# A change to a kernel

A Trainium2 kernel in raw Bass. Each change is traced through the code before it is run; then its result is given, and at the end why.

## The inputs

From the reference program:

~~~python
kernel_name = 'mk_vit_tower_cls_d1_tok_img256_r4_22a362'
~~~

The reference program's inputs, by name, type and shape:

~~~text
x: float32 [4, 64, 64, 64]
cls_tok: float32 [1, 1, 64]
L0_tok_conv1_w: float32 [16, 64]
L0_tok_conv1_b: float32 [16]
L0_tok_bn_gamma: float32 [16]
L0_tok_bn_beta: float32 [16]
L0_tok_bn_mean: float32 [16]
L0_tok_bn_var: float32 [16]
L0_tok_conv2_w: float32 [9, 16]
L0_tok_conv2_b: float32 [9]
L0_attn_fwd_log_real: float32 [64]
L0_attn_fwd_imag: float32 [64]
L0_attn_fwd_log_Delta: float32 [64]
L0_attn_fwd_B_real: float32 [64, 64]
L0_attn_fwd_B_imag: float32 [64, 64]
L0_attn_fwd_C_real: float32 [64, 64]
L0_attn_fwd_C_imag: float32 [64, 64]
L0_attn_fwd_D: float32 [64]
L0_attn_bwd_log_real: float32 [64]
L0_attn_bwd_imag: float32 [64]
L0_attn_bwd_log_Delta: float32 [64]
L0_attn_bwd_B_real: float32 [64, 64]
L0_attn_bwd_B_imag: float32 [64, 64]
L0_attn_bwd_C_real: float32 [64, 64]
L0_attn_bwd_C_imag: float32 [64, 64]
L0_attn_bwd_D: float32 [64]
L0_ffn_W1: float32 [64, 256]
L0_ffn_b1: float32 [256]
L0_ffn_Wg: float32 [256, 8]
L0_ffn_bg: float32 [8]
L0_ffn_Wd: float32 [8, 256, 64]
L0_ffn_bd: float32 [8, 64]
~~~

## The kernel

This version passes the check below. Parts that the changes do not touch are left out, as marked.

~~~python
import math
from contextlib import ExitStack
import numpy as np
import concourse.bass as bass
from concourse import mybir
ALU = mybir.AluOpType
ACT = mybir.ActivationFunctionType
AX = mybir.AxisListType
F32 = mybir.dt.float32
F32R = mybir.dt.float32r
B, C, HW = 4, 64, 64
CR, TAPS = 16, 9
F = HW
NS = 64
HID, EX = 256, 8
PAIRS = C * HW // 2
CH = 512
# ... lines 18 to 25 left out
class Tower:
    def __init__(self, nc, ctx, arrays, out):
# ... lines 28 to 32 left out
        def sb(name, shape, dt=F32):
            return ctx.enter_context(nc.sbuf_tensor(name, shape, dt))
# ... lines 35 to 49 left out
    def add_scan(self, nc, ctx):
        def sb(name, shape, dt=F32):
            return ctx.enter_context(nc.sbuf_tensor(name, shape, dt))
        self.uC = sb("uC", [128, B])
        self.decay = sb("decay", [128, 2])
        self.tab = sb("tab", [128, 2, 2, QUADS])
        self.LV = [sb(f"LV{n}", [128, 11, 128], F32R) for n in range(2)]
        self.N = [sb(f"N{n}", [128, 2, 2, 5, F], F32R) for n in range(2)]
        self.KI = [sb(f"KI{n}", [128, 2, 2, 2, F], F32R) for n in range(2)]
    def add_norm(self, nc, ctx):
        self.nc, self.at = nc, nc.sbuf_base
        ctx.enter_context(nc.sbuf_tensor("room", [128, 4 * PAIRS * 2], F32))
        self.u = [nc.alloc_sbuf_tensor_at(f"u{n}", [128, B, 2, QUADS], F32R, offset=self.at + 16 * PAIRS * n) for n in range(2)]
    def piece(self, name, value, b, first, shape, dt):
        return self.nc.alloc_sbuf_tensor_at(name, shape, dt, offset=self.at + 16 * PAIRS * value + 4 * PAIRS * b + 4 * first)
class Matrices:
    def __init__(self, nc, ctx):
        def sb(name, shape):
            return ctx.enter_context(nc.sbuf_tensor("m_" + name, shape, F32))
        self.ysc = sb("ysc", [3 * 2 * CR, 8])
        self.raw = sb("raw", [128, 4, 2])
        self.Bm = sb("Bm", [128, 2, 2, F])
        self.S = sb("S", [128, 40, 2])
        self.turn = sb("turn", [128, 10, 2, 2])
        self.M = sb("M", [128, 2, 2, 6, F])
        self.M0 = sb("M0", [128, 2, 2, F])
        self.by_re = sb("by_re", [128, 2, F])
# ... lines 77 to 82 stand in the diff
        def view(name, shape, dt):
            at[0] += 4 * math.prod(shape[1:])
            return nc.alloc_sbuf_tensor_at("m_" + name, shape, dt, offset=at[0] - 4 * math.prod(shape[1:]))
        self.img = view("img", [128, 2, PROW], F32)
        self.conv1L = view("conv1L", [128, 3, 2 * CR], F32)
        self.conv2L = view("conv2L", [YROWS, TAPS, 128], F32R)
        self.half = view("half", [128, 2, 2, QUADS // 2], F32)
class Rows:
    ITEMS = NCH + 1
    TPI = 2 * TILES
    NH = 6
    def __init__(self, nc, ctx, g):
        def sem(name):
            return ctx.enter_context(nc.semaphore("ex_" + name))
# ... lines 97 to 134 left out
    def rest(self, i, bank):
        P, n = self.rows(i), 128 * self.columns(i)
        self.nc.scalar.copy(self.hs[i % self.NH][0:P, 0:self.groups(i), :].rearrange("p t f -> p (t f)"),
                            bank[0:P, 0:n]).then_inc(self.rested, 1)
    def minus_sum(self, v, i):
# ... lines 140 to 143 left out
        self.nc.vector.tensor_reduce(self.stat[i % 2][0:P, 0, 0:T], self.hs[i % self.NH][0:P, 0:T, :], AX.X, ALU.add,
                                     negate=True).then_inc(self.summed, 1)
    def squares(self, act, i):
# ... lines 147 to 152 left out
        for t in range(self.groups(i)):
            last = self.nc.scalar.activation(self.xn[i % 3][0:P, t, :], self.hs[i % self.NH][0:P, t, :], ACT.Square, scale=float(F),
# ... lines 155 to 157 left out
    def factor(self, pool, i):
        gp, newton = self.nc.gpsimd, self.newton
# ... lines 160 to 164 left out
        gp.tensor_scalar(var, self.stat[i % 2][0:P, 1, 0:T], 1.0 / F ** 3, LN_EPS, ALU.mult, ALU.add).then_inc(newton, 1)
        pool.wait_ge(newton, 5 * i + 1)
        gp.tensor_tensor(guess, var, self.half[0:P, 0:T], ALU.pow).then_inc(newton, 1)
        pool.wait_ge(newton, 5 * i + 2)
        gp.tensor_tensor(corr, guess, guess, ALU.mult).then_inc(newton, 1)
        pool.wait_ge(newton, 5 * i + 3)
        gp.tensor_tensor(corr, corr, var, ALU.mult).then_inc(newton, 1)
        pool.wait_ge(newton, 5 * i + 4)
        gp.tensor_scalar(corr, corr, -0.5, 1.5, ALU.mult, ALU.add).then_inc(newton, 1)
        pool.wait_ge(newton, 5 * i + 5)
        gp.tensor_tensor(out, guess, corr, ALU.mult).then_inc(self.factored, 1)
    def normalise(self, act, i):
        act.wait_ge(self.factored, i + 1)
        P = self.rows(i)
        for t in range(self.groups(i)):
            last = self.nc.scalar.activation(self.xn[i % 3][0:P, t, :], self.hs[i % self.NH][0:P, t, :], ACT.Copy,
                                             scale=self.fac[i % 4][0:P, 3, t:t + 1])
# ... lines 182 to 190 left out
    def high(self, act, i, bank):
# ... lines 192 to 194 left out
        self.nc.scalar.copy(self.u[i % 2][0][:, 0:self.cols(i)], bank[:, 0:self.cols(i)]).then_inc(self.u_high, 1)
    def low(self, v, i, bank):
        v.wait_ge(self.u_high, i + 1)
        c = slice(0, self.cols(i))
        self.nc.vector.tensor_tensor(self.u[i % 2][1][:, c], bank[:, c], self.u[i % 2][0][:, c], ALU.subtract).then_inc(self.u_made, 1)
# ... lines 200 to 216 left out
    def part(self, v, i, h, par, low, whole, high):
        v.wait_ge(self.gelued, 4 * i + 2 * h + par + 1)
        self.nc.vector.tensor_tensor(low, whole, high, ALU.subtract).then_inc(self.parted, 1)
# ... lines 220 to 233 left out
def setup(nc, g, m):
    with ExitStack() as ctx:
        def sb(name, shape, dt=F32):
            return ctx.enter_context(nc.sbuf_tensor("s0_" + name, shape, dt))
        def ps(name, shape):
            return ctx.enter_context(nc.psum_tensor("p0_" + name, shape, F32))
        def sem(name):
            return ctx.enter_context(nc.semaphore("s0_" + name))
        rows = sb("rows", [8, 2, NS])
        Cin = sb("Cin", [F, 2, 3, NS])
        sgn = sb("sgn", [128, 1])
        w1o = sb("w1o", [CR, C])
        wk = sb("wk", [TAPS, CR + 1])
        w1d = sb("w1d", [CR, 2, C])
        wkd = sb("wkd", [TAPS, YROWS])
        bn5 = sb("bn5", [CR, 5])
        spread6 = sb("spread6", [CR, 6, CR])
        w2 = sb("w2", [YROWS, TAPS])
        w2p = sb("w2p", [YROWS, 2, TAPS], F32R)
        w2s = sb("w2s", [YROWS, TAPS])
        own = sb("own", [YROWS, 2])
        pC = ps("C", [128, 4, F])
        pS = ps("S", [128, 4, 2])
        pA = ps("A", [128, CR])
        pB = ps("B", [YROWS, TAPS])
        pN = ps("N", [3 * 2 * CR, 5])
        img_in = sem("img_in")
        ssm_in = sem("ssm_in")
        c_in = sem("c_in")
        conv_in = sem("conv_in")
        pool_const = sem("pool_const")
        dve = sem("dve")
# ... lines 266 to 272 stand in the diff
        with nc.Block() as block:
            vec = nc.vector
            steps = [0]
            def count(name):
                consts[name] = steps[0]
            @block.vector
            def _(v):
                def link(ins):
                    steps[0] += 1
                    ins.then_inc(dve, 1)
                    v.wait_ge(dve, steps[0])
                def tt(o, a, b, op):
                    link(vec.tensor_tensor(o, a, b, op))
                def ts(o, a, s1, s2, op0, op1=ALU.bypass):
                    link(vec.tensor_scalar(o, a, s1, s2, op0, op1) if s2 is not None
                         else vec.tensor_scalar(o, a, s1, None, op0))
                def stt(o, a, s, b, op0, op1):
                    link(vec.scalar_tensor_tensor(out=o, in0=a, scalar=s, in1=b, op0=op0, op1=op1))
                def copy(o, a):
                    link(vec.tensor_copy(o, a))
                def fill(o, c):
# ... lines 294 to 299 stand in the diff
                v.wait_ge(pool_const, 2)
                copy(spread6[:], g.ident[0:CR, 0:CR].unsqueeze(1).broadcast_to([CR, 6, CR]))
                link(vec.tensor_reduce(own[0:96], g.ident[0:96, 0:96].rearrange("p (r i o) -> p i r o", r=3, i=2),
                                       AX.XY, ALU.add))
                copy(g.center[:], g.ident[:])
                for h in range(2):
                    s = slice(64 * h, 64 * h + 64)
                    ts(g.center[s, s], g.ident[s, s], -1.0 / F, None, ALU.add)
                v.wait_ge(conv_in, 16 * 8)
                copy(w1d[:], w1o[:].unsqueeze(1).broadcast_to([CR, 2, C]))
                copy(wkd[:, 0:6 * CR].rearrange("k (r o) -> k r o", r=6), wk[:, 0:CR].unsqueeze(1).broadcast_to([TAPS, 6, CR]))
                copy(wkd[:, 6 * CR:], wk[:, CR:].broadcast_to([TAPS, 2]))
                count("conv_laid")
                v.wait_ge(ssm_in, 16 * 8)
                copy(rows[:, 1, :], rows[:, 0, :])
                count("ssm_laid")
                v.wait_ge(w_spread, 1)
                copy(m.ysc[:, 0:5], pN[:])
                cb, ga, be, mu, va = (m.ysc[:, n:n + 1] for n in range(5))
                ts(m.ysc[:, 5:6], va, BN_EPS, None, ALU.add)
                count("bnvar")
                copy(w2[:], pB[:])
                for b2 in range(2):
                    r = slice(C * b2, C * b2 + C)
                    copy(m.conv1L[r, :, CR * b2:CR * b2 + CR], pA[r, :].unsqueeze(1).broadcast_to([C, 3, CR]))
                copy(w2p[:, 0, :], w2[:])
                tt(w2p[:, 1, :], w2[:], w2p[:, 0, :], ALU.subtract)
                copy(w2s[:], w2p[:, 0, :])
                copy(w2s[32:64], w2p[32:64, 1, :])
                b2 = slice(3 * 2 * CR, YROWS)
                ts(w2s[b2], w2p[b2, 0, :], g.ident[b2, 96:97], None, ALU.mult)
                stt(w2s[b2], w2p[b2, 1, :], g.ident[b2, 97:98], w2s[b2], ALU.mult, ALU.add)
                for i in range(2):
                    ts(m.conv2L[:, :, C * i:C * i + C], w2s[:].unsqueeze(2).broadcast_to([YROWS, TAPS, C]),
                       own[:, i:i + 1], None, ALU.mult)
                v.wait_ge(sined, 1)
                link(vec.reciprocal(m.ysc[:, 7:8], m.ysc[:, 6:7]))
                tt(m.ysc[:, 6:7], ga, m.ysc[:, 7:8], ALU.mult)
                tt(m.ysc[:, 7:8], cb, mu, ALU.subtract)
                stt(m.ysc[:, 7:8], m.ysc[:, 7:8], m.ysc[:, 6:7], be, ALU.mult, ALU.add)
                s = lambda n: S[:, n, :]
                v.wait_ge(ssm_turned, 1)
                copy(raw[:], pS[:])
                count("raw")
                imag = raw[:, 1, :]
                v.wait_ge(exped, 2)
                stt(s(2), s(0), -1.0, s(1), ALU.mult, ALU.mult)
                count("ad")
                tt(s(3), imag, s(1), ALU.mult)
                magic = 1.5 * 2.0 ** 23
                ts(s(5), s(3), 1.0 / (2 * np.pi), magic, ALU.mult, ALU.add)
                ts(s(6), s(5), -magic, None, ALU.add)
                p1 = 6.28125
                p2 = float(np.float32(2 * np.pi - p1))
                p3 = float(2 * np.pi - p1 - p2)
                stt(s(7), s(6), -p1, s(3), ALU.mult, ALU.add)
                stt(s(7), s(6), -p2, s(7), ALU.mult, ALU.add)
                stt(s(7), s(6), -p3, s(7), ALU.mult, ALU.add)
                edge = float(np.nextafter(np.float32(np.pi), np.float32(0)))
                ts(s(7), s(7), edge, -edge, ALU.min, ALU.max)
                count("angle")
                ts(s(13), s(0), -1.0, None, ALU.mult)
                tt(s(14), s(13), s(13), ALU.mult)
                tt(s(15), imag, imag, ALU.mult)
# ... lines 364 to 410 stand in the diff
                pool.wait_ge(pool_const, 1)
                nc.gpsimd.affine_select(out=g.ident[:], in_=g.ident[:], compare_op=ALU.not_equal, fill=1.0,
                                        base=0, pattern=[[-1, 128]], channel_multiplier=1).then_inc(pool_const, 1)
                nc.gpsimd.iota(g.rank[:], pattern=[[-1, EX]], base=EX, channel_multiplier=0,
                               allow_small_or_imprecise_dtypes=True)
                nc.gpsimd.memset(g.hC[:], 0.0)
                nc.gpsimd.memset(g.bgc[:], 0.0)
                nc.gpsimd.memset(g.bd8[:], 0.0)
# ... lines 419 to 424 stand in the diff
                for n, at in enumerate((0, 1, 2, 7)):
                    for d in range(2):
                        act.dma_start(rows[2 * n + d:2 * n + d + 1, 0, :], dirs[d][at].rearrange("(a p) -> a p", a=1)).then_inc(ssm_in, 16)
                act.wait_ge(dve, consts["bnvar"])
                nc.scalar.activation(m.ysc[:, 6:7], m.ysc[:, 5:6], ACT.Sqrt).then_inc(sined, 1)
                act.wait_ge(dve, consts["raw"])
                nc.scalar.activation(S[:, 0, :], raw[:, 0, :], ACT.Exp).then_inc(exped, 1)
                nc.scalar.activation(S[:, 1, :], raw[:, 2, :], ACT.Exp).then_inc(exped, 1)
                act.wait_ge(dve, consts["ad"])
                nc.scalar.activation(S[:, 4, :], S[:, 2, :], ACT.Exp).then_inc(exped, 1)
# ... lines 435 to 440 stand in the diff
                pe.wait_ge(dve, consts["conv_laid"])
                nc.tensor.transpose(pA[:], w1d[:].rearrange("o b c -> o (b c)"), g.ident[0:CR, 0:CR])
                nc.tensor.transpose(pB[:], wkd[:], g.ident[0:TAPS, 0:TAPS])
                nc.tensor.matmul(pN[:], spread6[:].rearrange("o r p -> o (r p)"), bn5[:], start=True, stop=True).then_inc(w_spread, 1)
# ... lines 445 to 451 stand in the diff
                last.then_inc(c_turned, 1)
def slot_m(d, e):
    return 4 - e if d == FWD else e
def slot_n(d, k):
    return k if d == FWD else 4 - k
def state_matrices(nc, pool, g, m, sem):
    S, turn, M = m.S, m.turn, m.M
    step = sem("step")
    gp, steps = nc.gpsimd, [0]
    def link(ins):
        steps[0] += 1
        ins.then_inc(step, 1)
        pool.wait_ge(step, steps[0])
    def tt(o, a, b, op):
        link(gp.tensor_tensor(o, a, b, op))
    def ts(o, a, s1, s2=None, op0=ALU.mult, op1=ALU.bypass):
        link(gp.tensor_scalar(o, a, s1, s2, op0, op1) if s2 is not None else gp.tensor_scalar(o, a, s1, None, op0))
    def square(to, z):
        s = lambda n: S[:, n, :]
        gp.tensor_tensor(s(32), z[:, 0, :], z[:, 1, :], ALU.mult)
        tt(S[:, 30:32, :], z, z, ALU.mult)
        gp.tensor_tensor(s(33), s(30), s(31), ALU.subtract)
        gp.tensor_scalar(s(35), s(32), 2.0, None, ALU.mult)
        tt(s(34), s(30), s(31), ALU.add)
# ... lines 476 to 481 stand in the diff
    square(turn[:, 0], S[:, 22:24, :])
    for k in range(9):
        square(turn[:, k + 1], turn[:, k])
    link(gp.memset(g.tab[:, :, 0, 0:1], 1.0))
    link(gp.memset(g.tab[:, :, 1, 0:1], 0.0))
    for k in range(QUADS.bit_length() - 1):
        n = 2 ** k
        for d in range(2):
            t, half = g.tab[:, d, :, 0:n], [m.half[:, i, :, 0:n] for i in range(2)]
            gp.tensor_scalar(half[0], t, turn[:, k, 0, d:d + 1], None, ALU.mult)
            ts(half[1], t, turn[:, k, 1, d:d + 1])
            gp.tensor_tensor(g.tab[:, d, 0, n:2 * n], half[0][:, 0], half[1][:, 1], ALU.subtract)
            tt(g.tab[:, d, 1, n:2 * n], half[0][:, 1], half[1][:, 0], ALU.add)
    turned, kept = m.by_im, m.by_re
    def times(o, a, re, im, sign):
        gp.tensor_scalar(turned[:], a, im, None, ALU.mult)
        ts(kept[:], a, re)
        gp.tensor_tensor(o[:, 0], kept[:, 0], turned[:, 1], ALU.subtract if sign > 0 else ALU.add)
        tt(o[:, 1], kept[:, 1], turned[:, 0], ALU.add if sign > 0 else ALU.subtract)
    pool.wait_ge(m.b_in, 16 * 8)
    for d in range(2):
        ts(m.Bm[64:128, d, 1, :], m.Bm[64:128, d, 1, :], -1.0)
    for d in range(2):
        col = lambda n: S[:, n, d:d + 1]
# ... lines 506 to 509 left out
        gp.tensor_copy(m.M0[:, d], at(0)[:, 0:1].broadcast_to([128, 2, F]))
        at = lambda k: m.N[:, :, d, slot_n(d, k), :]
# ... lines 512 to 514 left out
def load_rest(sp, g, m):
    for d, (_, _, _, Br, Bi, _, _, _) in enumerate((g.ssm_f, g.ssm_b)):
        sp.dma_start(m.Bm[0:64, d, 0, :], Br).then_inc(m.b_in, 16)
        sp.dma_start(m.Bm[64:128, d, 0, :], Bi).then_inc(m.b_in, 16)
        sp.dma_start(m.Bm[0:64, d, 1, :], Bi).then_inc(m.b_in, 16)
        sp.dma_start(m.Bm[64:128, d, 1, :], Br).then_inc(m.b_in, 16)
    for par in range(2):
        sp.dma_start(g.W1d[F * par:F * par + F, :], g.W1).then_inc(m.ffn_in, 16)
    sp.dma_start(g.hC[0:F, 0:1], g.cls_tok.rearrange("a b f -> f (a b)")).then_inc(m.ffn_in, 16)
    sp.dma_start(g.b1c[:], g.b1.rearrange("(h p) -> p h", p=128), allow_slow_non_contiguous=True).then_inc(m.ffn_in, 16)
    sp.dma_start(g.WgT[:], g.Wg.rearrange("(h p) e -> p h e", p=128)).then_inc(m.ffn_in, 16)
    for h in range(2):
        sp.dma_start(g.WdT[:, h], g.Wd[:, 128 * h:128 * h + 128, :].rearrange("e p f -> p e f")).then_inc(m.ffn_in, 16)
    for par in range(2):
        sp.dma_start(g.bgc[2 * EX * par:2 * EX * par + EX, :], g.bg.rearrange("(e a) -> e a", a=1)).then_inc(m.ffn_in, 16)
    for t in range(4 * TILES):
        sp.dma_start(g.bd8[EX * t:EX * t + EX, t % (2 * TILES), :], g.bd).then_inc(m.ffn_in, 16)
    sp.wait_ge(m.ffn_in, 16 * FFN_LOADS)
# ... lines 533 to 536 left out
def involution(nc, g, m):
    CPI = HW * HW // CH
    ROWS = CH // HW
    NW = 3
    PART_AT = 5
    with ExitStack() as ctx:
        def sem(name):
            return ctx.enter_context(nc.semaphore("inv_" + name))
        prod = ctx.enter_context(nc.sbuf_tensor("inv_prod", [128, TAPS, ROWS, HW], F32))
        yf = ctx.enter_context(nc.sbuf_tensor("inv_yf", [3 * 2 * CR, CH], F32))
        ysb = [ctx.enter_context(nc.sbuf_tensor(f"inv_ysb{n}", [YROWS, CH], F32R)) for n in range(2)]
        pY = ctx.enter_context(nc.psum_tensor("inv_pY", [3 * 2 * CR, CH], F32))
        pW = [ctx.enter_context(nc.psum_tensor(f"inv_pW{n}", [128, ROWS, HW], F32)) for n in range(NW)]
        pS = ctx.enter_context(nc.psum_tensor("inv_pS", [128, CH], F32))
        reduced = sem("reduced")
        relued = sem("relued")
        parted = sem("parted")
        weighed = sem("weighed")
        filtered = sem("filtered")
        added = sem("added")
        moved = sem("moved")
        onesrow = sem("onesrow")
        def tap(k):
            dh, dw = k // 3 - 1, k % 3 - 1
            lo, hi = max(0, -dw), HW - max(0, dw)
# ... lines 562 to 567 stand in the diff
                body(bp, 2 * k + 1, 1, (bp, 2 * k + 2))
                body(bp, 2 * k + 2, 0, (bp, 2 * k + 3))
            body(bp, CPI - 1, 1, (1, 0) if bp == 0 else None)
        with nc.Block() as block:
            @block.tensor
# ... lines 573 to 578 stand in the diff
                def weigh(bp, hc, u, k):
                    n = bp * CPI + hc
                    if k == 0:
                        pe.wait_ge(parted, n + 1)
                    if k >= NW or not starts(bp, hc):
                        pe.wait_ge(filtered, n * TAPS + k - NW + 1)
                    nc.tensor.matmul(pW[k % NW][:], m.conv2L[:, k, :], ysb[u][:], start=True, stop=True).then_inc(weighed, 1)
                def body(bp, hc, u, following):
                    n = bp * CPI + hc
# ... lines 588 to 593 stand in the diff
                        for j in range(4):
                            last = nc.tensor.matmul(pS[:, 128 * j:128 * j + 128], prod[:, k, 2 * j:2 * j + 2, :], g.ident[:],
# ... lines 596 to 605 stand in the diff
                for bp in range(2):
                    chunks(pe, bp, body)
            @block.scalar
            def _(act):
                act.wait_ge(onesrow, 1)
                def relu(bp, hc, u):
                    n = bp * CPI + hc
                    act.wait_ge(reduced, n + 1)
                    if not starts(bp, hc):
                        act.wait_ge(parted, n)
                    nc.scalar.activation(yf[:], pY[:], ACT.Relu, bias=m.ysc[:, 7:8], scale=m.ysc[:, 6:7])
                    if bp > 0 or not (isinstance(hc, int) and hc < 2):
                        act.wait_ge(weighed, (n - 1) * TAPS)
                    nc.scalar.activation(ysb[u][0:3 * 2 * CR, :], pY[:], ACT.Relu, bias=m.ysc[:, 7:8],
                                         scale=m.ysc[:, 6:7]).then_inc(relued, 1)
                def body(bp, hc, u, following):
                    n = bp * CPI + hc
                    if following:
                        relu(*following, 1 - u)
                    act.wait_ge(added, (n + 1) * TAPS)
                    src = pS[:].rearrange("p (j r b c) -> p r b c j", j=2, r=2, b=2)
                    dst = g.hT[:].rearrange("p b r (c j) -> p r b c j", c=C)
                    for r in range(2):
                        last = nc.scalar.copy(dst[:, r, 2 * bp:2 * bp + 2, :, bass.ds(2 * hc, 2)], src[:, r])
# ... lines 630 to 634 left out
            def _(v):
                for k in range(TAPS):
                    _, dw, lo, hi = tap(k)
                    if dw:
                        edge = prod[:, k, :, 0:1] if dw < 0 else prod[:, k, :, HW - 1:HW]
                        nc.vector.memset(edge, 0.0)
                for n in range(2):
                    last = nc.vector.memset(ysb[n][3 * 2 * CR:YROWS, :].bitcast(F32), 1.0)
                last.then_inc(onesrow, 1)
                def part(bp, hc, u):
                    v.wait_ge(relued, bp * CPI + hc + 1)
                    low = slice(2 * 2 * CR, 3 * 2 * CR)
                    nc.vector.tensor_tensor(ysb[u][low], yf[low], ysb[u][low], ALU.subtract).then_inc(parted, 1)
                def body(bp, hc, u, following):
                    n = bp * CPI + hc
                    for k in range(TAPS):
# ... lines 651 to 656 stand in the diff
                        rows = m.img[:, bp, bass.ds(hc * CH + (1 + dh) * HW, CH)].rearrange("p (r w) -> p r w", w=HW)
                        nc.vector.tensor_tensor(prod[:, k, :, lo:hi], pW[k % NW][:, :, lo:hi],
                                                rows[:, :, lo + dw:hi + dw], ALU.mult).then_inc(filtered, 1)
                part(0, 0, 0)
                for bp in range(2):
                    chunks(v, bp, body)
            @block.gpsimd
            def _(pool):
                state_matrices(nc, pool, g, m, sem)
            @block.sync
            def _(sp):
                load_rest(sp, g, m)
def norm_and_matrices(nc, g, m):
    ITEMS = NCH + 1
    TPI = 2 * TILES
    NC, NU = 3, 2
    with ExitStack() as ctx:
        def sem(name):
            return ctx.enter_context(nc.semaphore("nm_" + name))
        def sb(name, shape, dt=F32):
            return ctx.enter_context(nc.sbuf_tensor("nm_" + name, shape, dt))
        def ps(name, shape):
            return ctx.enter_context(nc.psum_tensor("nm_p" + name, shape, F32))
# ... lines 680 to 682 left out
        pC = [ps(f"C{n}", [128, CH]) for n in range(NC)]
# ... lines 684 to 712 left out
        with nc.Block() as block:
            @block.tensor
            def _(pe):
                def turn_in(i):
                    if i >= NC:
                        pe.wait_ge(normed, i - NC + 1)
                    for j in range(columns(i)):
                        src = g.hC[:] if is_cls(i) else hflat[:, i * CH + 128 * j:i * CH + 128 * j + 128]
                        last = nc.tensor.matmul(pC[i % NC][0:rows(i), 128 * j:128 * j + 128], src, g.center[:],
# ... lines 722 to 744 left out
                for k in range(ITEMS + 2):
# ... lines 746 to 749 left out
                    if k == 1:
                        for d in range(2):
                            first = 0 if d == FWD else 1
                            ins = nc.tensor.matmul(pK[:, d, :, :], m.M0[:, d, :, :], m.N[:, 0, d, first:first + 4, :],
# ... lines 754 to 760 left out
            def _(act):
                def squares(i):
# ... lines 763 to 766 left out
                    nc.scalar.activation(sq[i % 2][0:P, 0:T, :].rearrange("p t f -> p (t f)"), pC[i % NC][0:P, 0:F * T],
# ... lines 768 to 774 left out
                def high(i):
                    act.wait_ge(turned, i + 1)
                    if is_cls(i):
                        nc.scalar.copy(g.uC[:], pU[i % NU][:, 0:B]).then_inc(high_made, 1)
                        return
                    if by_pool(i):
                        if i >= 4:
                            act.wait_ge(low_by_pool, low_count(i - 4))
                        nc.scalar.copy(whole[i // 2 % 2][:], pU[i % NU][:])
                    nc.scalar.copy(uflat[0][:, span(i)], pU[i % NU][:]).then_inc(high_made, 1)
                for k in range(ITEMS + 2):
# ... lines 786 to 791 left out
                    if k == 4:
                        nc.scalar.copy(g.N[0][:], m.N[:]).then_inc(highs, 1)
                    if k in (6, 8, 14):
# ... lines 795 to 797 left out
                        nc.scalar.copy(g.LV[0][:, 4 * n:4 * n + c, :], pT[n % 2][:, 0:c, :]).then_inc(highs, 1)
            @block.vector
            def _(v):
                def scale(i):
# ... lines 802 to 805 left out
                    nc.vector.tensor_tensor(xn[i % 2][0:P, 0:T, :], pC[i % NC][0:P, 0:F * T].rearrange("p (t f) -> p t f", f=F),
# ... lines 807 to 813 left out
                def total_up(i):
# ... lines 815 to 818 left out
                    nc.vector.tensor_reduce(total[i % 2][0:P, 0:T], sq[i % 2][0:P, 0:T, :], AX.X, ALU.add).then_inc(summed, 1)
                def low(i):
                    v.wait_ge(high_made, i + 1)
                    nc.vector.tensor_tensor(uflat[1][:, span(i)], pU[i % NU][:], uflat[0][:, span(i)], ALU.subtract).then_inc(low_made, 1)
# ... lines 823 to 827 left out
                def inputs_high(d):
# ... lines 829 to 831 left out
                    for r in (lo, hi):
                        last = nc.vector.scalar_tensor_tensor(out=K0[r, d, :], in0=g.ident[r, r], scalar=m.raw[r, 3, d:d + 1],
                                                              in1=power(d, 0)[r], op0=ALU.mult, op1=ALU.add)
# ... lines 835 to 839 left out
                def inputs_low(d):
                    v.wait_ge(step, 2 * d + 2)
                    for r, which, j, k in plans[d]:
                        nc.vector.tensor_tensor(g.KI[1][r, d, which, j, :], value(d, r, k), g.KI[0][r, d, which, j, :],
                                                ALU.subtract)
                def weights_low(n):
                    c = 4 if n < 2 else 3
                    v.wait_ge(highs, n + 2)
                    nc.vector.tensor_tensor(g.LV[1][:, 4 * n:4 * n + c, :], pT[n % 2][:, 0:c, :], g.LV[0][:, 4 * n:4 * n + c, :],
                                            ALU.subtract).then_inc(lv_parted, 1)
                for k in range(ITEMS + 2):
                    if there(k - 2):
                        scale(k - 2)
# ... lines 853 to 865 left out
            def _(pool):
                def variance(i):
# ... lines 868 to 871 left out
                    nc.gpsimd.tensor_scalar(var[i % 2][0:P, 0:T], total[i % 2][0:P, 0:T], 1.0 / F, LN_EPS, ALU.mult, ALU.add).then_inc(varied, 1)
                def refine(i):
# ... lines 874 to 880 left out
                    nc.gpsimd.tensor_scalar(c, c, -0.5, 1.5, ALU.mult, ALU.add).then_inc(newton, 1)
# ... lines 882 to 885 left out
                def low(i):
                    pool.wait_ge(high_made, i + 1)
                    nc.gpsimd.tensor_tensor(uflat[1][:, span(i)], whole[i // 2 % 2][:], uflat[0][:, span(i)],
                                            ALU.subtract).then_inc(low_by_pool, 1)
# ... lines 890 to 894 left out
                for k in range(ITEMS + 2):
# ... lines 896 to 900 left out
                    if k == 7:
                        pool.wait_ge(highs, 1)
                        nc.gpsimd.tensor_tensor(g.N[1][:], m.N[:], g.N[0][:], ALU.subtract)
def state_space(nc, g, m, f):
# ... lines 905 to 908 left out
    with ExitStack() as ctx:
        def sem(name):
            return ctx.enter_context(nc.semaphore("ssm_" + name))
        def sb(name, shape):
            return ctx.enter_context(nc.sbuf_tensor("ssm_" + name, shape, F32))
        pV = [[ctx.enter_context(nc.psum_tensor(f"ssm_v{n}{t}", [128, CH], F32)) for t in range(2)] for n in range(2)]
        pY = [ctx.enter_context(nc.psum_tensor(f"ssm_y{n}", [128, CH], F32)) for n in range(4)]
        rot = [sb(f"rot{n}", [128, 2, CH]) for n in range(2)]
        free = m.N[:].rearrange("p a b s f -> p (a b s f)")
        z = [free[:, CH * n:CH * n + CH] for n in range(2)]
        back = [sb(f"back{n}", [128, CH]) for n in range(2)]
        zP = [[ctx.enter_context(nc.sbuf_tensor(f"ssm_z{n}{t}", [128, 2, QUADS + 1], F32R)) for t in range(2)] for n in range(2)]
# ... lines 921 to 953 left out
        with nc.Block() as block:
            @block.tensor
            def _(pe):
# ... lines 957 to 979 left out
                def leave(b, s):
                    d, h = ORDER[s]
                    for q in range(2):
# ... lines 983 to 999 left out
                        for n in range(2):
                            for value, weight in PARTS:
                                last = nc.tensor.matmul(out, g.N[weight][:, n, d, first:first + 2, :], before(zP[n][value], d, h),
                                                        start=False, stop=(n == 1 and (value, weight) == PARTS[-1]))
                        last.then_inc(yielded, 1)
                def leave_class(b):
# ... lines 1006 to 1008 left out
                    for n in range(2):
                        for value in range(2):
                            last = whole(out, [w[:, n, BWD, 3, :] for w in g.N], zP[n][value][:, BWD, 0:1].bitcast(F32),
# ... lines 1012 to 1029 left out
                def batch(b, more):
                    for s in range(STEPS):
                        if s + 1 < STEPS:
                            enter(b, s + 1, not (b == 0 and s + 1 < 2))
                        elif more:
# ... lines 1035 to 1046 left out
            def _(v):
# ... lines 1048 to 1052 left out
                def step(b, s, n0):
# ... lines 1054 to 1061 left out
                    nc.vector.tensor_tensor(r[:, 0, :], r[:, 0, :], r[:, 1, :], ALU.add).then_inc(turned, 1)
                    if n == FIRST + 5:
                        v.wait_ge(f.w1_made, 2)
                        nc.vector.tensor_tensor(f.W1P[1][:], pV[(n - 1) % 2][1][:, 0:HID], f.W1P[0][:], ALU.subtract).then_inc(f.w1_parted, 1)
# ... lines 1066 to 1069 left out
                    nc.vector.tensor_tensor_scan(zz[:], g.decay[:, d:d + 1].broadcast_to([128, CH]), r[:, 0, :], initial,
                                                 ALU.mult, ALU.add).then_inc(scanned, 1)
# ... lines 1072 to 1078 left out
                    if n == FIRST + 5:
                        v.wait_ge(f.bd_high, 1)
                        half = slice(f.TPI * EX, 2 * f.TPI * EX)
                        nc.vector.tensor_tensor(f.bdP[half], g.bd8[half].rearrange("k t f -> k (t f)"), f.bdh[half], ALU.subtract).then_inc(f.bd_parted, 1)
                    v.wait_ge(highs, n + 1)
                    for t in range(2):
                        last = nc.vector.tensor_tensor(after(zP[t][1], d, h), back[t][:], after(zP[t][0], d, h), ALU.subtract)
                    last.then_inc(stated, 1)
                v.wait_ge(cls_g, 2)
                nc.vector.tensor_tensor(zP[0][1][:, FWD, 0:1], pY[0][:, 0:1], zP[0][0][:, FWD, 0:1], ALU.subtract).then_inc(start, 1)
# ... lines 1089 to 1097 left out
            def _(act):
                act.wait_ge(cls_y, 1)
                nc.scalar.copy(zP[0][0][:, FWD, 0:1], pY[0][:, 0:1]).then_inc(cls_g, 1)
                nc.scalar.activation(act_c[:, 0:1], pY[1][0:F, 0:1], ACT.Gelu).then_inc(cls_g, 1)
                def high(b, s):
                    act.wait_ge(backed, b * STEPS + s + 1)
                    for t in range(2):
                        last = nc.scalar.copy(after(zP[t][0], *ORDER[s]), back[t][:])
# ... lines 1106 to 1109 left out
                def rows_ahead(n):
# ... lines 1111 to 1116 left out
                    if k == 4:
                        act.wait_ge(f.w1_made, 1)
                        nc.scalar.copy(f.W1P[0][:], pV[n % 2][1][:, 0:HID]).then_inc(f.w1_made, 1)
                        f.normalise(act, 0)
                        half = slice(f.TPI * EX, 2 * f.TPI * EX)
                        nc.scalar.copy(f.bdh[half], g.bd8[half].rearrange("k t f -> k (t f)"))
                        nc.scalar.copy(f.bdP[0:f.TPI * EX], g.bd8[0:f.TPI * EX].rearrange("k t f -> k (t f)")).then_inc(f.bd_high, 1)
# ... lines 1124 to 1133 left out
                def batch(b, first, more):
                    for n in range(YPB):
# ... lines 1136 to 1139 left out
                        elif n == 2 * (STEPS - 1) and more:
# ... lines 1141 to 1157 left out
            def _(pool):
                pool.wait_ge(cls_g, 2)
                nc.gpsimd.tensor_tensor(g.hC[0:F, :], g.hC[0:F, :], act_c[:, 0:1].broadcast_to([F, B]), ALU.add).then_inc(cls_a, 1)
                pool.wait_ge(cls_a, 1)
                def rows_ahead(k):
                    if k == 0:
# ... lines 1164 to 1168 left out
                        for par in range(2):
                            for value in range(2):
                                nc.gpsimd.tensor_copy(f.WgP[:, value, par, :, 16 * par:16 * par + EX], g.WgT[:])
                            last = nc.gpsimd.tensor_tensor(f.WgP[:, 0, par, :, 16 * par + EX:16 * par + 2 * EX], g.WgT[:], f.Wgh[:],
                                                           ALU.subtract)
# ... lines 1174 to 1180 left out
                    if k == 6:
                        pool.wait_ge(f.wg_high, 2)
                        nc.gpsimd.tensor_tensor(f.WdP[1][:], g.WdT[:].rearrange("p h e f -> p h (e f)"), f.WdP[0][:], ALU.subtract).then_inc(f.wd_parted, 1)
                def batch(b):
                    for n in range(YPB):
# ... lines 1186 to 1188 left out
                        if n < YPB - 1:
# ... lines 1190 to 1193 left out
                            nc.gpsimd.tensor_tensor(t, t, act_y[n % 4][:], ALU.add).then_inc(summed, 1)
                        else:
                            c = g.hC[0:F, bass.ds(b, 1)]
                            nc.gpsimd.tensor_tensor(c, c, act_c[:, 1:2], ALU.add).then_inc(summed, 1)
                for b in range(B):
                    batch(b)
def experts(nc, g, f):
# ... lines 1201 to 1204 left out
    with ExitStack() as ctx:
        def sem(name):
            return ctx.enter_context(nc.semaphore("ex_" + name))
        def sb(name, shape, dt=F32):
            return ctx.enter_context(nc.sbuf_tensor("ex_" + name, shape, dt))
        def ps(name, shape):
            return ctx.enter_context(nc.psum_tensor("ex_p" + name, shape, F32))
# ... lines 1212 to 1237 left out
        consts = sem("consts")
# ... lines 1239 to 1254 left out
        with nc.Block() as block:
# ... lines 1256 to 1356 left out
            def _(act):
# ... lines 1358 to 1364 left out
                def keep_gate(i):
# ... lines 1366 to 1369 left out
                    nc.scalar.copy(gT[:, 0:P], pT[:, 0:P]).then_inc(gate_kept, 1)
# ... lines 1371 to 1376 left out
                def tanh(i):
                    act.wait_ge(dv, GATE * i + 3)
                    P, T = rows(i), groups(i)
                    nc.scalar.activation(gl[0:P, 2, 0:T], gl[0:P, 0, 0:T], ACT.Tanh, scale=0.5).then_inc(tanhed, 1)
# ... lines 1381 to 1406 left out
            def _(v):
# ... lines 1408 to 1421 left out
                def choose_best(i):
# ... lines 1423 to 1429 left out
                    nc.vector.tensor_reduce(G(3), logits, AX.X, ALU.add).then_inc(dv, 1)
# ... lines 1431 to 1433 left out
                    nc.vector.tensor_tensor(G(0), G(3), wide(s(0)), ALU.subtract).then_inc(dv, 1)
# ... lines 1435 to 1445 left out
                def weigh_best(i):
# ... lines 1447 to 1452 left out
                    nc.vector.tensor_scalar(G(4), G(2), -0.5, 0.5, ALU.mult, ALU.add).then_inc(dv, 1)
# ... lines 1454 to 1456 left out
                    nc.vector.tensor_reduce(s(2), inverse[0:P, 0:T, :], AX.X, ALU.add).then_inc(dv, 1)
# ... lines 1458 to 1467 left out
                def finish(i):
# ... lines 1469 to 1473 left out
                    nc.vector.tensor_tensor(res[i % 2][0:P, 0:T, :], bias[i % 2][0:P, 0:T, :], picked[i % 2][0:P, 0:T, :],
                                            ALU.add).then_inc(finished, 1)
# ... lines 1476 to 1513 left out
                nc.vector.memset(inverse[:, :, EX:], -float(EX)).then_inc(consts, 1)
                v.wait_ge(consts, 1)
# ... lines 1516 to 1522 left out
            def _(pool):
                def tree(i, k):
# ... lines 1525 to 1530 left out
                    nc.gpsimd.tensor_tensor(s4[0:P, 0:T], m[:, :, 0:4 * F], m[:, :, 4 * F:], ALU.add).then_inc(halved, 1)
                    pool.wait_ge(halved, b + 1)
                    nc.gpsimd.tensor_tensor(s2[0:P, 0:T], s4[0:P, 0:T, 0:2 * F], s4[0:P, 0:T, 2 * F:], ALU.add).then_inc(quartered, 1)
                    pool.wait_ge(quartered, b + 1)
                    nc.gpsimd.tensor_tensor(s1[0:P, 0:T], s2[0:P, 0:T, 0:F], s2[0:P, 0:T, F:], ALU.add).then_inc(eighthed, 1)
# ... lines 1536 to 1539 left out
                    nc.gpsimd.tensor_tensor(picked[i % 2][0:P, first:first + T], s1[0:P, 0:T], hs[i % NH][0:P, first:first + T],
                                            ALU.add).then_inc(reduced, 1)
# ... lines 1542 to 1549 left out
            def _(sp):
                rows_out = g.out[:, 1:, :].rearrange("b (h j p q r) c -> b q h p j (r c)", h=2, j=TILES, p=128, q=2, r=2)
                for i in range(NCH):
                    sp.wait_ge(finished, i + 1)
                    sp.dma_start(rows_out[i // 4, i % 4 // 2, i % 2],
                                 res[i % 2][:].rearrange("p (j r) c -> p j (r c)", r=2)).then_inc(stored[i % 2], 16)
                sp.wait_ge(finished, ITEMS)
                sp.dma_start(g.out[:, 0, :], res[NCH % 2][0:B, 0, :]).then_inc(cls_stored, 16)
                sp.wait_ge(cls_stored, 16)
                for n in range(2):
                    sp.wait_ge(stored[n], 16 * NCH // 2)
SSM_NAMES = ["log_real", "imag", "log_Delta", "B_real", "B_imag", "C_real", "C_imag", "D"]
# ... lines 1562 to 1579 left out
~~~

## The check

Each version is built for the chip and then run in the instruction-level simulator with its race detector on. The run must end, and the outputs must be finite and agree with the reference within bounds. A version can fail by a data race, a semaphore race, a deadlock, NaN or inf, wrong values, a read of memory that it has not written, or a refusal by the build. The simulator fills memory that was never written with NaN and refuses most reads of bytes that still belong to an earlier tile. The race detector takes semaphore waits and drains, with what follows from them, as order. Queue order serves between TensorE's matmuls and transposes, except in the row-tile case below; on another engine it does not order a compute instruction's write after an earlier compute instruction's read, whatever the distance. It also counts as data races, when nothing orders them, two engines on one PSUM bank and 32-partition quadrant, reads included; two matmuls from different row tiles of one tiling mode into one bank and quadrant; and two Pool instructions in which different Q7 cores both read or both write the same 16 partitions, the cores being counted from each operand's start partition. A wait on an engine's compute instruction covers its earlier compute instructions. Most reads of SBUF or PSUM bytes last written under another tensor's name are refused, padding included.

## Change 1, to the kernel above

~~~diff
--- before.py
+++ after.py
@@ -77,6 +77,7 @@
         self.by_im = sb("by_im", [128, 2, F])
         self.ffn_in = ctx.enter_context(nc.semaphore("ffn_in"))
         self.b_in = ctx.enter_context(nc.semaphore("b_in"))
+        self.second_in = ctx.enter_context(nc.semaphore("second_in"))
         self.N = sb("N", [128, 2, 2, 5, F])
     def add_pictures(self, nc, g):
         at = [g.at]
@@ -266,7 +267,7 @@
         exped = sem("exped")
         sined = sem("sined")
         ssm_turned = sem("ssm_turned")
-        c_turned = sem("c_turned")
+        c_turned, c_laid = sem("c_turned"), sem("c_laid")
         w_spread = sem("w_spread")
         consts = {}
         img, raw, S = m.img, m.raw, m.S
@@ -294,6 +295,7 @@
                     link(vec.memset(o, c))
                 fill(sgn[0:64], 1.0)
                 fill(sgn[64:128], -1.0)
+                count("sgn")
                 fill(m.M[:, :, :, 5, :], 0.0)
                 fill(m.conv1L[:], 0.0)
                 fill(own[:], 1.0)
@@ -364,47 +366,22 @@
                 tt(s(14), s(14), s(15), ALU.add)
                 ts(s(14), s(14), 1e-12, None, ALU.max)
                 link(vec.reciprocal(s(15), s(14)))
-                tt(s(16), s(13), s(15), ALU.mult)
-                stt(s(17), imag, -1.0, s(15), ALU.mult, ALU.mult)
-                v.wait_ge(c_in, 16 * 4)
-                for d in range(2):
-                    copy(Cin[:, d, 2, :], Cin[:, d, 0, :])
-                count("c_laid")
-                v.wait_ge(exped, 3)
-                v.wait_ge(sined, 3)
-                tt(s(10), s(9), s(9), ALU.mult)
-                ts(s(10), s(10), -2.0, 1.0, ALU.mult, ALU.add)
-                tt(s(11), s(4), s(10), ALU.mult)
-                tt(s(12), s(4), s(8), ALU.mult)
-                ts(s(18), s(11), -1.0, None, ALU.add)
-                tt(s(19), s(16), s(18), ALU.mult)
-                tt(s(20), s(17), s(12), ALU.mult)
-                tt(s(19), s(19), s(20), ALU.subtract)
-                tt(s(20), s(16), s(12), ALU.mult)
-                tt(s(21), s(17), s(18), ALU.mult)
-                tt(s(20), s(20), s(21), ALU.add)
-                tt(s(21), s(4), s(4), ALU.mult)
-                tt(g.decay[:], s(21), s(21), ALU.mult)
-                v.wait_ge(c_turned, 1)
-                for d in range(2):
-                    ts(m.N[:, 0, d, slot_n(d, 0), :], pC[:, 2 * d, :], sgn[:, 0:1], None, ALU.mult)
-                    ts(m.N[:, 1, d, slot_n(d, 0), :], pC[:, 2 * d + 1, :], -1.0, None, ALU.mult)
             @block.sync
             def _(sp):
-                def image(bp):
+                def image(bp, landed):
                     sp.dma_start(img[:, bp, HW:HW + HW * HW],
-                                 g.x[2 * bp:2 * bp + 2].rearrange("b c h w -> (b c) (h w)")).then_inc(img_in, 16)
+                                 g.x[2 * bp:2 * bp + 2].rearrange("b c h w -> (b c) (h w)")).then_inc(landed, 16)
                 sp.dma_start(w1o[:, :], g.conv1_w).then_inc(conv_in, 16)
                 sp.dma_start(wk[:, 0:CR], g.conv2_w).then_inc(conv_in, 16)
                 sp.dma_start(wk[:, CR:CR + 1], g.conv2_b.rearrange("(k a) -> k a", a=1)).then_inc(conv_in, 16)
                 for n, v in enumerate((g.conv1_b, g.bn_gamma, g.bn_beta, g.bn_mean, g.bn_var)):
                     sp.dma_start(bn5[:, n:n + 1], v.rearrange("(p a) -> p a", a=1)).then_inc(conv_in, 16)
-                image(0)
+                image(0, img_in)
                 for d, (_, _, _, _, _, Cr, Ci, _) in enumerate((g.ssm_f, g.ssm_b)):
                     sp.dma_start(Cin[:, d, 0, :], Cr).then_inc(c_in, 16)
                     sp.dma_start(Cin[:, d, 1, :], Ci).then_inc(c_in, 16)
-                image(1)
-                sp.wait_ge(img_in, 32)
+                image(1, m.second_in)
+                sp.wait_ge(img_in, 16)
             @block.gpsimd
             def _(pool):
                 nc.gpsimd.memset(g.ident[:], 0.0).then_inc(pool_const, 1)
@@ -419,6 +396,10 @@
                 for bp in range(2):
                     nc.gpsimd.memset(img[:, bp, 0:HW], 0.0)
                     nc.gpsimd.memset(img[:, bp, PROW - HW:PROW], 0.0)
+                pool.wait_ge(c_in, 16 * 4)
+                for d in range(2):
+                    last = nc.gpsimd.tensor_copy(Cin[:, d, 2, :], Cin[:, d, 0, :])
+                last.then_inc(c_laid, 1)
             @block.scalar
             def _(act):
                 dirs = (g.ssm_f, g.ssm_b)
@@ -435,6 +416,11 @@
                 act.wait_ge(dve, consts["angle"])
                 nc.scalar.activation(S[:, 8, :], S[:, 7, :], ACT.Sin).then_inc(sined, 1)
                 nc.scalar.activation(S[:, 9, :], S[:, 7, :], ACT.Sin, scale=0.5).then_inc(sined, 1)
+                act.wait_ge(c_turned, 1)
+                act.wait_ge(dve, consts["sgn"])
+                for d in range(2):
+                    nc.scalar.activation(m.N[:, 0, d, slot_n(d, 0), :], pC[:, 2 * d, :], ACT.Copy, scale=sgn[:, 0:1])
+                    nc.scalar.activation(m.N[:, 1, d, slot_n(d, 0), :], pC[:, 2 * d + 1, :], ACT.Copy, scale=-1.0)
             @block.tensor
             def _(pe):
                 pe.wait_ge(pool_const, 2)
@@ -445,7 +431,7 @@
                 pe.wait_ge(dve, consts["ssm_laid"])
                 nc.tensor.transpose(pS[:].rearrange("p n d -> p (n d)"), rows[:].rearrange("n r s -> n (r s)"),
                                     g.ident[0:8, 0:8]).then_inc(ssm_turned, 1)
-                pe.wait_ge(dve, consts["c_laid"])
+                pe.wait_ge(c_laid, 1)
                 for d in range(2):
                     nc.tensor.transpose(pC[:, 2 * d, :], Cin[:, d, 0:2, :], g.ident[0:F, 0:F])
                     last = nc.tensor.transpose(pC[:, 2 * d + 1, :], Cin[:, d, 1:3, :], g.ident[0:F, 0:F])
@@ -476,6 +462,24 @@
         ts(s(34), s(34), -1.0, 2.0, ALU.mult, ALU.add)
         gp.tensor_tensor(to[:, 0, :], s(33), s(34), ALU.mult)
         tt(to[:, 1, :], s(35), s(34), ALU.mult)
+    s = lambda n: S[:, n, :]
+    imag = m.raw[:, 1, :]
+    gp.tensor_tensor(s(16), s(13), s(15), ALU.mult)
+    gp.tensor_tensor(s(17), imag, s(15), ALU.mult)
+    tt(s(10), s(9), s(9), ALU.mult)
+    ts(s(17), s(17), -1.0)
+    ts(s(10), s(10), -2.0, 1.0, ALU.mult, ALU.add)
+    gp.tensor_tensor(s(12), s(4), s(8), ALU.mult)
+    tt(s(11), s(4), s(10), ALU.mult)
+    gp.tensor_tensor(s(20), s(17), s(12), ALU.mult)
+    ts(s(18), s(11), -1.0, None, ALU.add)
+    gp.tensor_tensor(s(21), s(17), s(18), ALU.mult)
+    tt(s(19), s(16), s(18), ALU.mult)
+    tt(s(19), s(19), s(20), ALU.subtract)
+    tt(s(20), s(16), s(12), ALU.mult)
+    tt(s(20), s(20), s(21), ALU.add)
+    tt(s(21), s(4), s(4), ALU.mult)
+    tt(g.decay[:], s(21), s(21), ALU.mult)
     ts(S[:, 36, :], S[:, 10, :], 1.0)
     ts(S[:, 37, :], S[:, 8, :], 1.0)
     square(S[:, 22:24, :], S[:, 36:38, :])
@@ -562,6 +566,8 @@
             return dh, dw, lo, hi
         def starts(bp, hc):
             return bp == 0 and isinstance(hc, int) and hc == 0
+        def starts_second(bp, hc):
+            return bp == 1 and isinstance(hc, int) and hc == 0
         def chunks(eng, bp, body):
             body(bp, 0, 0, (bp, 1))
             with eng.Fori(0, CPI // 2 - 1) as k:
@@ -573,6 +579,8 @@
             def _(pe):
                 def reduce(bp, hc):
                     n = bp * CPI + hc
+                    if starts_second(bp, hc):
+                        pe.wait_ge(m.second_in, 16)
                     pe.wait_ge(relued, n)
                     nc.tensor.matmul(pY[:], m.conv1L[:].rearrange("p r o -> p (r o)"),
                                      m.img[:, bp, bass.ds(HW + hc * CH, CH)], start=True, stop=True).then_inc(reduced, 1)
@@ -588,6 +596,10 @@
                     for k in range(TAPS):
                         if k == 0 and following:
                             reduce(*following)
+                        if k + NW < TAPS:
+                            weigh(bp, hc, u, k + NW)
+                        elif following:
+                            weigh(*following, 1 - u, k + NW - TAPS)
                         pe.wait_ge(filtered, n * TAPS + k + 1)
                         if k == 0:
                             pe.wait_ge(moved, n)
@@ -596,10 +608,6 @@
                                                     is_transpose=True, start=(k == 0 and j == 0),
                                                     stop=(k == TAPS - 1 and j == 3))
                         last.then_inc(added, 1)
-                        if k + NW < TAPS:
-                            weigh(bp, hc, u, k + NW)
-                        elif following:
-                            weigh(*following, 1 - u, k + NW - TAPS)
                 reduce(0, 0)
                 for k in range(NW):
                     weigh(0, 0, 0, k)
@@ -651,6 +659,8 @@
                         if k == PART_AT and following:
                             part(*following, 1 - u)
                         dh, dw, lo, hi = tap(k)
+                        if k == 0 and starts_second(bp, hc):
+                            v.wait_ge(m.second_in, 16)
                         v.wait_ge(weighed, n * TAPS + k + 1)
                         if not starts(bp, hc):
                             v.wait_ge(added, (n - 1) * TAPS + k + 1)
~~~

### Trace

**Step 1, the hunks in order.**
- `Matrices`: adds semaphore `second_in`.
- `setup` semaphores: adds `c_laid`.
- Vector in `setup`: adds `count("sgn")`. It removes everything after `reciprocal(s(15), s(14))`: s(16) to s(21), `g.decay`, the `Cin` copy and the `m.N` writes, with the waits on `c_in`, `exped` 3, `sined` 3 and `c_turned`.
- Sync: `image(1, m.second_in)`, and only `img_in` 16 is awaited.
- Pool in `setup`: copies `Cin[:, d, 0]` to `Cin[:, d, 2]` and increments `c_laid`.
- Scalar: four `ACT.Copy` activations from `pC` into `m.N`.
- PE in `setup`: waits on `c_laid`, not on a `dve` count.
- `state_matrices`: the S arithmetic and `g.decay` on Pool.
- `involution`: `starts_second`, two waits on `second_in`, and `weigh` moved ahead of the transposes of the same k.

**Step 2, second image.** The DMA writes `img[:, 1, HW:HW+4096]` and may outlive the `setup` block. Who reads those bytes first? PE reads them in `reduce(1, 0)`, called from `body(0, 7, 1, (1, 0))` at k == 0. There hc is the int 0, so `pe.wait_ge(m.second_in, 16)` is emitted. Later calls with bp = 1 follow that wait on the same engine. Vector reads them in `body(1, 0, ...)`, where `if k == 0 and starts_second(bp, hc)` waits before the first product. Apart from that `reduce(1, 0)`, bodies with bp = 0 read image 0 only, which `img_in` 16 covers. Pool's border memsets touch 0:HW and PROW-HW:PROW, and the call order is unchanged. One DMA posts the full 16 on a semaphore that no other DMA shares, so 16 means landed, as the Trainium skill's DMA page requires. `second_in` lives in the `Matrices` context, so closing `setup` does not free it. Both readers are covered.

**Step 3, `Cin`.** Four loads give `c_in` = 64. Pool waits on `16 * 4`, copies two [64, 64] slices, and the second increments `c_laid`; a wait on it covers the first copy. PE reads planes 0:2 and 1:3. Planes 0 and 1 come from the DMAs, which PE reaches through Pool's wait. Both copies start at partition 0, so each Q7 core keeps its own 16 partitions. The operands are SBUF fp32, legal on Pool. Pool's earlier work waits only on its own `pool_const`, so no cycle arises.

**Step 4, PSUM in `setup`.** Previously PE wrote `pC` only after Vector's `raw` copy, since `count("c_laid")` came later. Now `pC` may be written while Vector reads `pN`, `pB`, `pA` or `pS`. Do they share a bank? By size, all five tensors would fit in 2 KiB if packed: 1024 B for `pC`, 32 for `pS`, 64 for `pA`, 36 for `pB` and 20 for `pN`. The passing kernel decides it. PE transposes into `pS` after `ssm_laid`, a count that precedes Vector's `v.wait_ge(w_spread, 1)` and its copies of `pN`, `pB` and `pA`. Nothing orders that `pS` write against those reads, and quadrant 0 is common to both. Packed tensors would have raced already, so each tensor has its own bank. The PE write to `pC` therefore meets no reader of another tensor in its bank. For `pC` itself, Scalar reads after `c_turned` 1, placed on the last transpose.

**Step 5, `m.N` on Scalar.** `scale=sgn[:, 0:1]` needs both halves of `sgn`. `count("sgn")` records the linked count after both fills, and Scalar waits on it. The vector function is traced before the scalar one, as for `consts["bnvar"]`, so the key exists. The Scalar page gives `func(scale * in + bias)` with a per-partition pointer scale; `normalise` uses the same Copy form. Values are `pC * ±1` and `pC * -1`, identical to the removed lines. Destination slots stay `slot_n(d, 0)`: 0 and 4. PSUM source and SBUF destination are legal on this engine.

**Step 6, crossing the block end.** `S[:, 4]`, `S[:, 8]`, `S[:, 9]` and `m.N` are written by Scalar and read by Pool in the next block with no explicit semaphore. Is the block end an order? The passing code relies on it for Scalar: the last `hT` copy of `involution` has no later PE step awaiting its `moved`, yet the next block reads `hT` and reuses PSUM. Pool's unsignalled border memsets, read by Vector afterwards, rely on it too. Vector's s(13) and s(15) are linked as well.

**Step 7, Pool arithmetic.** Can a read overtake an unlinked write?
- s(16) and s(17) are unlinked; the linked s(10) square covers both before s(17) is negated.
- s(12) is unlinked; the linked s(11) covers it before `s(20) = s(17)*s(12)`.
- s(20) is covered by the linked s(18).
- s(21) reads s(18) after its link and is covered by the linked s(19) product.
- s(20) is rewritten only after the linked subtraction that read it; s(21) only after the linked addition that read it.

Values: s(17) = -(imag·s15), s(10) = 1-2·s9², s(19) = s16·s18 - s17·s12, s(20) = s16·s12 + s17·s18, decay = (s4²)². All match the removed text. `ts(s(18), s(11), -1.0, None, ALU.add)` passes op0 = add. Counts of `step` come from `steps[0]`, so the extra links shift nothing. All operands start at partition 0. No other printed engine writes S or `g.decay` in this block. Lines 506 to 509 and 512 to 514 are left out.

**Step 8, PE reorder.** `weigh(n, k+3)` waits on `filtered` ≥ 9n+k+1, exactly the wait that followed already. For k = 6, `weigh(n+1, 0)` waits on 9(n+1)-2 = 9n+7, again equal.
- First trip, n = 0, k = 0: weigh 3 overwrites `pW[0]` after `filtered` 1; product 0 has read it.
- k = 6: it also needs `parted` n+2. Vector's `part` comes at k = 5 after `relued` n+2. Scalar's `relu(n+1)` needs `reduced` n+2 (issued at k = 0), `parted` n+1 and `weighed` 9n. None needs the transposes of (n, 6).
- Vector at (n, k) needs `added` 9(n-1)+k+1, from the previous chunk, and `weighed` 9n+k+1, issued three taps before.
- `moved` n at k = 0 needs `added` 9n only.
- Last chunk, n = 15: k = 0..5 weigh up to tap 8; k = 6..8 have no `following`, and only the transposes remain.

`ysb[1-u]` is rewritten after `weighed` 9n, when chunk n-1 is through. `pS`, `pY` and each `pW` fill a 2 KiB bank, so the new interleaving disturbs no accumulation bits. No cycle forms.

**Step 9, weighing.** No fault is found. The riskiest new access is the `pC` write, now free of Vector's PSUM reads; separate banks, shown by the older `pS` overlap, close it. Next is Pool reading Scalar's S columns across the block end, which `setup`'s existing unsignalled writes also depend on. The second image is closed by the two `m.second_in` waits. The forecast is a pass.

Verdict before the run: it passes the check (chance of passing: 88 in 100).

### Result

The version passed the check. It also gave the right result on a Trainium2 chip.

## Why change 1 passed

A near version failed with a semaphore race:

~~~text
SemaphoreRace: SP (I-262) waits for semaphore $123 img_in >= 16, which can be met by SP (I-196) (incremented it to 16) and also by SP (I-201) (incremented it to 32): on hardware the wait may pass after either.
~~~

From that version to this one:

~~~diff
--- before.py
+++ after.py
@@ -78,5 +78,5 @@
         self.ffn_in = ctx.enter_context(nc.semaphore("ffn_in"))
         self.b_in = ctx.enter_context(nc.semaphore("b_in"))
-        self.img_in = ctx.enter_context(nc.semaphore("img_in"))
+        self.second_in = ctx.enter_context(nc.semaphore("second_in"))
         self.N = sb("N", [128, 2, 2, 5, F])
     def add_pictures(self, nc, g):
@@ -259,5 +259,5 @@
         pB = ps("B", [YROWS, TAPS])
         pN = ps("N", [3 * 2 * CR, 5])
-        img_in = m.img_in
+        img_in = sem("img_in")
         ssm_in = sem("ssm_in")
         c_in = sem("c_in")
@@ -369,7 +369,7 @@
             @block.sync
             def _(sp):
-                def image(bp):
+                def image(bp, landed):
                     sp.dma_start(img[:, bp, HW:HW + HW * HW],
-                                 g.x[2 * bp:2 * bp + 2].rearrange("b c h w -> (b c) (h w)")).then_inc(img_in, 16)
+                                 g.x[2 * bp:2 * bp + 2].rearrange("b c h w -> (b c) (h w)")).then_inc(landed, 16)
                 sp.dma_start(w1o[:, :], g.conv1_w).then_inc(conv_in, 16)
                 sp.dma_start(wk[:, 0:CR], g.conv2_w).then_inc(conv_in, 16)
@@ -377,9 +377,9 @@
                 for n, v in enumerate((g.conv1_b, g.bn_gamma, g.bn_beta, g.bn_mean, g.bn_var)):
                     sp.dma_start(bn5[:, n:n + 1], v.rearrange("(p a) -> p a", a=1)).then_inc(conv_in, 16)
-                image(0)
+                image(0, img_in)
                 for d, (_, _, _, _, _, Cr, Ci, _) in enumerate((g.ssm_f, g.ssm_b)):
                     sp.dma_start(Cin[:, d, 0, :], Cr).then_inc(c_in, 16)
                     sp.dma_start(Cin[:, d, 1, :], Ci).then_inc(c_in, 16)
-                image(1)
+                image(1, m.second_in)
                 sp.wait_ge(img_in, 16)
             @block.gpsimd
@@ -581,5 +581,5 @@
                     n = bp * CPI + hc
                     if starts_second(bp, hc):
-                        pe.wait_ge(m.img_in, 32)
+                        pe.wait_ge(m.second_in, 16)
                     pe.wait_ge(relued, n)
                     nc.tensor.matmul(pY[:], m.conv1L[:].rearrange("p r o -> p (r o)"),
@@ -661,5 +661,5 @@
                         dh, dw, lo, hi = tap(k)
                         if k == 0 and starts_second(bp, hc):
-                            v.wait_ge(m.img_in, 32)
+                            v.wait_ge(m.second_in, 16)
                         v.wait_ge(weighed, n * TAPS + k + 1)
                         if not starts(bp, hc):
~~~

The riskiest place is the second picture's load, which the change lets run past the end of `setup`. `image(0, img_in)` and `image(1, m.second_in)` give each load its own counter. `sp.wait_ge(img_in, 16)` can then be met only by picture 0. `pe.wait_ge(m.second_in, 16)` and `v.wait_ge(m.second_in, 16)` hold the first readers of picture 1.

The near version incremented one `img_in` for both loads while SP waited for only 16. The message says that wait can be met by I-196 (to 16) and also by I-201 (to 32). These are likely the loads of pictures 0 and 1, since they are the two SP increments of `img_in`. For two loads that each add 16, as here, the checker's rule is that an increment which the wait did not count must be ordered after the wait or after the increments that the wait counted; the load of picture 1 was ordered after neither.

The Trainium skill's DMA page gives the physical reason. Up to 16 engines each add 1 and finish independently, so early completions of picture 1 can fill the count while picture 0 is still landing. It asks for one semaphore per in-flight slot. Harm from the near version on a chip was not run.

The kernel before the change shared `img_in` safely, because its only wait, `sp.wait_ge(img_in, 32)`, needed both full loads.

The trace in hindsight. The forecast was right. Step 2 decided it: "One DMA posts the full 16 on a semaphore that no other DMA shares".

A false statement, in step 1: "It removes everything after `reciprocal(s(15), s(14))`: s(16) to s(21)". The removed Vector lines also write s(10), s(11) and s(12). Step 7 does trace their Pool replacements, so nothing was lost.

The counts in step 8 hold on recounting: 9n+k+1, 9n+7 and `parted` n+2.

Step 6 leans partly on left-out lines for `moved`, and infers the order at the block end from the passing code. Step 7 leaves lines 506 to 509 and 512 to 514 unseen. The checker's pass settles for this kernel that the block crossing and the bank separation inferred in step 4 raise no report.

To carry over. When a change lets one of two DMAs that share a semaphore stay in flight past a lowered wait, check that no other DMA's increments can meet that wait, and that every engine that reads the late data first waits on that load's own full count, directly or through another engine's wait.
